# A change to a kernel

A Trainium2 kernel in raw Bass. Each change is traced through the code before it is run; then its result is given, and at the end why.

## The inputs

From the reference program:

~~~python
kernel_name = 'mk_vit_tower_d2_tok_img768_r4_787efd'
~~~

The reference program's inputs, by name, type and shape:

~~~text
x: float32 [64, 64, 64, 3]
L0_tok_W: float32 [768, 192]
L0_tok_b: float32 [192]
L0_tok_pos_emb: float32 [16, 192]
L0_attn_W_qkv: float32 [192, 576]
L0_attn_b_qkv: float32 [576]
L0_ffn_phi: float32 [4, 256, 192]
L0_ffn_w1: float32 [4, 192, 768]
L0_ffn_b1: float32 [4, 768]
L0_ffn_w2: float32 [4, 768, 192]
L0_ffn_b2: float32 [4, 192]
L1_attn_qA: float32 [192, 48]
L1_attn_qB: float32 [48, 192]
L1_attn_kA: float32 [192, 48]
L1_attn_kB: float32 [48, 192]
L1_attn_vA: float32 [192, 48]
L1_attn_vB: float32 [48, 192]
L1_attn_o_w: float32 [192, 192]
L1_ffn_Wg: float32 [192, 4]
L1_ffn_bg: float32 [4]
L1_ffn_Wge: float32 [4, 192, 8]
L1_ffn_bge: float32 [4, 8]
L1_ffn_W1: float32 [32, 192, 768]
L1_ffn_b1: float32 [32, 768]
L1_ffn_W2: float32 [32, 768, 192]
L1_ffn_b2: float32 [32, 192]
~~~

## The kernel

This version passes the check below. Parts that the changes do not touch are left out, as marked.

~~~python
import numpy as np
import concourse.bass as bass
from concourse import mybir
from contextlib import ExitStack
F32 = mybir.dt.float32
BF16 = mybir.dt.bfloat16
U32 = mybir.dt.uint32
I32 = mybir.dt.int32
ACT = mybir.ActivationFunctionType
ALU = mybir.AluOpType
AX = mybir.AxisListType
P = 128
IMAGES, PATCHES, D = 64, 16, 192
TOKENS = IMAGES * PATCHES
TILES = TOKENS // P
TILE_IMAGES = P // PATCHES
KD, NKD = 96, 2
PATCH_CHUNKS = 768 // P
EPS = 1e-5
BIG = float(2.0 ** 100)
SLOT_E, SLOTS, HID = 4, 256, 768
ALL_SLOTS = SLOT_E * SLOTS
SLOT_CHUNKS = ALL_SLOTS // P
HC = HID // P
HALF = HID // 2
# ... lines 26 to 31 stand in the diff
MOE_TILES = (TOPK * TOKENS + EXPERTS * (P - 1)) // P
LANE_BITS = 7
class Chain:
    def __init__(self, eng, sem, base=0, turn=None):
        self.eng, self.sem, self.base, self.n, self.turn = eng, sem, base, 0, turn
    def after(self, ins):
        self.n += 1
        ins.then_inc(self.sem, 1)
        self.eng.wait_ge(self.sem, self.base + self.n)
        if self.turn is not None:
            self.eng.sem_inc(self.turn, 1)
class Scope(ExitStack):
    ended = []
    def __init__(self, nc, stage):
        super().__init__()
        self.nc, self.stage = nc, stage
    def sb(self, name, shape, dt=F32):
        return self.enter_context(self.nc.sbuf_tensor(f"{self.stage}_{name}", shape, dt))
    def ps(self, name, shape, dt=F32):
        return self.enter_context(self.nc.psum_tensor(f"{self.stage}_{name}", shape, dt))
    def sem(self, name):
        sem = self.nc.alloc_semaphore(f"{self.stage}_{name}")
        Scope.ended.append(sem)
        return sem
    @staticmethod
    def retire(nc):
        nc.clear_and_free_semaphores(Scope.ended)
        nc.all_engine_barrier()
        Scope.ended = []
    def block(self):
        return self.enter_context(self.nc.Block())
def keep_busy(pe, g, bank, products):
    for _ in range(products):
        pe.matmul(bank[:, 0:P], g.ident[:], g.ident[:], start=True, stop=True)
def embed(nc, g, xT, tokW, pos_rows, tok_b_rows):
    with Scope(nc, "emb") as s:
        x_sb = s.sb("x", [P, PATCH_CHUNKS, TOKENS])
        w_sb = s.sb("w", [P, PATCH_CHUNKS, D])
        pos = s.sb("pos", [P, D])
        tokb = s.sb("tokb", [P, D])
        acc = [s.ps(f"acc{i}", [P, 512]) for i in range(TILES)]
        w_in = [s.sem(f"w_in{j}") for j in range(PATCH_CHUNKS)]
        rows_in, bias_ready, acc_ready, h_done = (s.sem(n) for n in ("rows_in", "bias_ready", "acc_ready", "h_done"))
        block = s.block()
        @block.sync
        def _(sp):
            for j in range(PATCH_CHUNKS):
                sp.dma_start(w_sb[:, j, :], tokW[:, j, :]).then_inc(w_in[j], 16)
                sp.dma_start(x_sb[:, j, :], xT[:, j, :]).then_inc(w_in[j], 16)
            sp.dma_start(g.phi[:], g.d_phi).then_inc(g.phi_in, 16)
            sp.dma_start(g.w1[:], g.d_w1).then_inc(g.w1_in, 16)
            sp.dma_start(g.w2[:], g.d_w2).then_inc(g.w2_in, 16)
        @block.scalar
        def _(act):
            act.dma_start(g.ident[:], g.d_ident).then_inc(g.ident_in, 16)
            act.dma_start(pos[:], pos_rows).then_inc(rows_in, 16)
            act.dma_start(tokb[:], tok_b_rows).then_inc(rows_in, 16)
        @block.tensor
        def _(pe):
            pe.wait_ge(g.ident_in, 16)
            keep_busy(pe, g, acc[-1], 6)
            for j in range(PATCH_CHUNKS):
                pe.wait_ge(w_in[j], 32)
                for i in range(TILES):
                    mm = pe.matmul(acc[i][:, 0:D], x_sb[:, j, i * P:(i + 1) * P], w_sb[:, j, :],
                                   start=(j == 0), stop=(j == PATCH_CHUNKS - 1))
                    if j == PATCH_CHUNKS - 1:
                        mm.then_inc(acc_ready, 1)
        @block.vector
        def _(dve):
            dve.wait_ge(rows_in, 32)
            dve.tensor_tensor(pos[:], pos[:], tokb[:], ALU.add).then_inc(bias_ready, 1)
            dve.wait_ge(bias_ready, 1)
            for i in range(TILES):
                dve.wait_ge(acc_ready, i + 1)
                dve.tensor_tensor(g.h[:, i, :], acc[i][:, 0:D], pos[:], ALU.add).then_inc(h_done, 1)
            dve.wait_ge(h_done, TILES)
def layernorm(nc, g, stage, banks=None, loads=(), loaded=None):
    with Scope(nc, stage) as s:
# ... lines 111 to 114 left out
        stats_ready, mv_ready, step, var_ready, sd_ready, xn_ready, t_ready, xnT_done = (
# ... lines 116 to 142 left out
        def _(pe):
            pe.wait_ge(g.ident_in, 16)
            keep_busy(pe, g, psT[-1], 16)
            for i in range(TILES):
                pe.wait_ge(xn_ready, i + 1)
                for k in range(NKD):
                    at = (i % 2 * NKD + k) * P
                    tr = pe.transpose(psT[i // 2][0:KD, at:at + P], g.xn[:, i, k * KD:(k + 1) * KD], g.ident[:])
                tr.then_inc(t_ready, 1)
        @block.scalar
        def _(act):
            act.wait_ge(var_ready, 1)
            act.activation(sd[:], ve[:], ACT.Sqrt).then_inc(sd_ready, 1)
            for j in range(TILES // 2):
                act.wait_ge(t_ready, 2 * j + 2)
                for k in range(NKD):
                    src = psT[j][0:KD, :].rearrange("p (i k c) -> p i k c", i=2, k=NKD)[:, :, k, :]
                    dst = g.xnT[:, k, 2 * j * P:(2 * j + 2) * P].rearrange("p (i c) -> p i c", i=2)
                    act.activation(dst, src, ACT.Copy).then_inc(xnT_done, 1)
HEADS_U = 6
KEYS_DEEP = 3
class Attend:
# ... lines 165 to 181 left out
    def scores(self, pe, u, operands):
# ... lines 183 to 186 left out
        for b in range(2):
            q, k = operands(u, b)
            mm = pe.matmul(self.sc[u % 2][:, b, 0:3 * P], q, k, start=True, stop=True)
        mm.then_inc(self.sc_ready, 1)
    def transposes(self, pe, u):
# ... lines 192 to 194 left out
        for hd in range(HEADS_U):
            tr = pe.transpose(self.pt[hd // 4][:, (hd % 4) * P:(hd % 4 + 1) * P], self.prob[:, u % 2, hd, :], self.g.ident[:])
# ... lines 197 to 238 left out
def attention0(nc, g, a):
    DH, GH = 16, 6
# ... lines 241 to 248 left out
        w_in, qk_ready, qk_done, v_ready, v_done, step = (
            s.sem(n) for n in ("w_in", "qk_ready", "qk_done", "v_ready", "v_done", "step"))
# ... lines 251 to 332 left out
            def finish(u):
                i, grp = u // 2, u % 2
                hs = g.h[:, i, grp * 96:(grp + 1) * 96]
                dve.wait_ge(t.av_ready, u + 1)
                dve.tensor_tensor(o[:, u % 2, :].rearrange("p (h d) -> p h d", h=GH),
                                  t.av[u % 2][:, 0:GH * DH].rearrange("p (h d) -> p h d", h=GH),
                                  t.rinv[:, u % 2, :].unsqueeze(2).to_broadcast([P, GH, DH]), ALU.mult).then_inc(t.av_done, 1)
                dve.wait_ge(t.av_done, u + 1)
                c.after(dve.tensor_tensor(hs, hs, o[:, u % 2, :], ALU.add))
# ... lines 342 to 353 left out
def attention1(nc, g, a):
    DH, GH, RANK = 32, 3, 48
# ... lines 356 to 358 left out
    with Scope(nc, "at1") as s:
# ... lines 360 to 368 left out
        w_in, rot_ready, low_ready, low_done, qk_ready, cs_done, rope_done, v_ready, v_done, oT_ready, o_ready, prob_ready, step = (
            s.sem(n) for n in ("w_in", "rot_ready", "low_ready", "low_done", "qk_ready", "cs_done", "rope_done", "v_ready",
                               "v_done", "oT_ready", "o_ready", "prob_ready", "step"))
# ... lines 372 to 385 left out
        parts = [(x, grp, half) for x in range(2) for grp in range(2) for half in range(2)]
# ... lines 387 to 470 left out
        def _(dve):
            c = Chain(dve, step)
            dve.wait_ge(w_in, 16 * len(loads))
            for x in range(2):
                src = wb[:, x, :].rearrange("p (h r d) -> p h r d", h=HEADS_U, r=2)
                dst = wr[:, x, :].rearrange("p (h r d) -> p h r d", h=HEADS_U, r=2)
                dve.tensor_scalar(dst[:, :, 0, :], src[:, :, 1, :], -1.0, None, ALU.mult).then_inc(rot_ready, 1)
                dve.tensor_copy(dst[:, :, 1, :], src[:, :, 0, :]).then_inc(rot_ready, 1)
            for n, (x, grp, half) in enumerate(parts):
                dst = (t.qT[0:KD] if x == 0 else t.kT[:])[:, grp, half * 512:(half + 1) * 512]
# ... lines 481 to 487 left out
            def finish(u):
                dve.wait_ge(o_ready, u + 1)
                dve.tensor_tensor(g.h[:, u, :], g.h[:, u, :], t.av[u % 2][:, 256:256 + D], ALU.add).then_inc(t.av_done, 1)
# ... lines 491 to 509 left out
def slot_weights(nc, g, CT, Dn, zn):
    with Scope(nc, "slw") as s:
# ... lines 512 to 520 left out
            s.sem(n) for n in ("step", "cl_ready", "lg_ready", "cmax_ready", "cexp_ready", "rz_ready", "cw_ready", "tp_ready",
                               "ct_done", "dl_ready", "dsub_ready", "dexp_ready", "dsum_ready", "dn_done"))
        block = s.block()
        def chunks(bank):
# ... lines 525 to 532 left out
        def _(pe):
            pe.wait_ge(g.phi_in, 16)
            def transposed(bank, src, ready):
                for c in range(SLOT_CHUNKS):
                    tr = pe.transpose(chunks(bank)[:, c, :], src[:, c * P:(c + 1) * P], g.ident[:])
                tr.then_inc(ready, 1)
            def logits(i):
                if i >= 2:
                    pe.wait_ge(lg_ready, i - 1)
                for half in range(2):
                    for k in range(NKD):
                        mm = pe.matmul(cl[:, i % 2, half, :], g.xnT[:, k, i * P:(i + 1) * P],
# ... lines 545 to 548 left out
            for i in range(TILES + 1):
# ... lines 550 to 554 left out
                if i >= 1:
                    pe.wait_ge(cw_ready, i)
# ... lines 557 to 562 left out
        def _(act):
            def leave(i):
                act.wait_ge(cl_ready, i + 1)
                if i >= 2:
                    act.wait_ge(dl_ready, i - 1)
                    act.wait_ge(cmax_ready, i - 1)
                act.activation(lg[:, i % 2, :].rearrange("p (a c) -> p a c", a=2), cl[:, i % 2], ACT.Copy).then_inc(lg_ready, 1)
            leave(0)
            for i in range(TILES + 1):
# ... lines 572 to 581 left out
                if i < TILES:
                    act.wait_ge(rz_ready, i + 1)
                    act.activation(ex[:, b, :], ex[:, b, :], ACT.Copy, scale=rz[:, b:b + 1]).then_inc(cw_ready, 1)
                if i >= 1:
                    act.wait_ge(tp_ready, i)
                    act.activation(tile(CT, i - 1), chunks(tp), ACT.Copy).then_inc(ct_done, 1)
                if i < TILES:
                    act.wait_ge(dsub_ready, i + 1)
                    act.activation(tile(Dn, i), tile(Dn, i), ACT.Exp).then_inc(dexp_ready, 1)
        @block.vector
        def _(dve):
# ... lines 593 to 603 left out
            for i in range(TILES):
# ... lines 605 to 609 left out
                dve.wait_ge(cexp_ready, SLOT_E * (i + 1))
                c.after(dve.tensor_reduce(zsum[:, b:b + 1], ze[:, b, :], AX.X, ALU.add))
                dve.reciprocal(rz[:, b:b + 1], zsum[:, b:b + 1]).then_inc(rz_ready, 1)
                if i + 1 < TILES:
                    maximum(i + 1)
                dve.wait_ge(rz_ready, i + 1)
                c.after(dve.tensor_scalar(zn[:, i, :], ze[:, b, :], rz[:, b:b + 1], None, ALU.mult))
                if i >= 1:
                    sums(i - 1)
            sums(TILES - 1)
        @block.gpsimd
        def _(pool):
            for i in range(TILES):
# ... lines 623 to 633 stand in the diff
        b_in, step, g_ready, one, rest1, two, three, b_done, g_out = (
# ... lines 635 to 650 stand in the diff
        @block.tensor
        def _(pe):
            pe.wait_ge(g.w1_in, 16)
# ... lines 654 to 680 stand in the diff
        @block.vector
        def _(dve):
            c = Chain(dve, step)
            dve.wait_ge(b_in, 16)
            c.after(dve.tensor_copy(bp[:, 0, :], b1f[:, 0, :]))
            c.after(dve.tensor_tensor(b1f[:, 1, :], b1f[:, 0, :], bp[:, 0, :], ALU.subtract))
            c.after(dve.tensor_copy(bp[:, 1, :], b1f[:, 1, :]))
            dve.tensor_tensor(bp[:, 2, :], b1f[:, 1, :], bp[:, 1, :], ALU.subtract).then_inc(b_done, 1)
# ... lines 689 to 900 stand in the diff
                                                  zn[:, bass.ds(t, 1), e:e + 1].rearrange("p o e -> p (o e)"),
                                                  acc[:], ALU.mult, ALU.add)
# ... lines 903 to 940 stand in the diff
    SETS = TILES * G1 + TILES
    LOWEST = float(np.finfo(np.float32).min)
    with Scope(nc, "rte") as s:
        wg = s.sb("wg", [KD, NKD, G1 + EXPERTS])
        bg = s.sb("bg", [P, G1 + EXPERTS])
        tri, ones = s.sb("tri", [P, P]), s.sb("ones", [P, P])
        tri32 = s.sb("tri32", [P, EXPERTS, EXPERTS])
        steps = s.sb("steps", [P, TILES])
        lane, tile_lane = s.sb("lane", [P, P]), s.sb("tile_lane", [P, MOE_TILES])
# ... lines 950 to 965 left out
        part = s.sb("part", [P, 2, 2, TILES, G1])
        gate = s.sb("gate", [P, 2, 2, TILES])
        both = s.sb("both", [P, SETS, E1])
# ... lines 969 to 972 left out
        cnt, need, base, incl = (s.sb(n, [P, EXPERTS]) for n in ("cnt", "need", "base", "incl"))
# ... lines 974 to 976 left out
        val_ready, mask_ready, tile_ready, row_in_ready = (s.sem(n) for n in ("val_ready", "mask_ready", "tile_ready", "row_in_ready"))
        quarter = TILES * TOPK // 4
        c_in, lg_ready, ones_ready, diff_ready, exp_ready, sel_ready, pos_ready, in_ready, step = (
            s.sem(n) for n in ("c_in", "lg_ready", "ones_ready", "diff_ready", "exp_ready", "sel_ready", "pos_ready",
                               "in_ready", "step"))
        xn_out, row_ready, owner_ready, owner_out, slot_done = (
            s.sem(n) for n in ("xn_out", "row_ready", "owner_ready", "owner_out", "slot_done"))
# ... lines 984 to 990 left out
        def _(sp):
            sp.dma_start(xn_dram.rearrange("(i p) d -> p i d", p=P), g.xn[:]).then_inc(xn_out, 16)
            sp.wait_ge(xn_out, 16)
# ... lines 994 to 1002 left out
        def _(pe):
            pe.wait_ge(c_in, 16 * len(loads))
            for i in range(TILES):
                for k in range(NKD):
                    mm = pe.matmul(ps_lg[:, i * 36:(i + 1) * 36], g.xnT[:, k, i * P:(i + 1) * P], wg[:, k, :],
                                   start=(k == 0), stop=(k == NKD - 1))
            mm.then_inc(lg_ready, 1)
# ... lines 1010 to 1013 left out
            pe.matmul(ps_cnt[:, 0:EXPERTS], ones[:], cum[:, TILES, :], start=True, stop=True).then_inc(pos_ready, 1)
            pe.wait_ge(owner_ready, 1)
            pe.matmul(ps_cnt[0:1, P:P + MOE_TILES], owner[:], g.ident[:, 0:MOE_TILES], start=True, stop=True).then_inc(owner_out, 1)
            for n in range(TILES * TOPK):
# ... lines 1018 to 1020 left out
                mm = pe.matmul(ps_row[:, 0:2 * MOE_TILES], in_lane[:, n, :], row_in[:, n].rearrange("p a t -> p (a t)"), start=(n == 0), stop=(n == TILES * TOPK - 1))
# ... lines 1022 to 1027 left out
        def _(dve):
# ... lines 1029 to 1098 left out
            for n in range(0, TILES * TOPK, quarter):
                at = slice(n, n + quarter)
# ... lines 1101 to 1114 left out
def expert_tiles(nc, g, a, rt, xn_dram, y_dram):
    DEEP = 3
    ROUNDS = MOE_TILES // DEEP
    with Scope(nc, "ext") as s:
        w1 = s.sb("w1", [KD + 1, DEEP, NKD, HID])
        w2 = s.sb("w2", [P, DEEP, HC, D])
        b2 = s.sb("b2", [P, DEEP, D])
        x = s.sb("x", [P, DEEP, D])
        xT = s.sb("xT", [KD + 1, DEEP, NKD, P])
        H = s.sb("H", [P, DEEP, HC, P])
        y = s.sb("y", [P, DEEP, D])
        xi, yi = ([s.sb(f"{n}{i}", [P, 1], U32) for i in range(DEEP)] for n in ("xi", "yi"))
        hp = [s.ps(f"hp{i}", [P, 2, 512]) for i in range(DEEP)]
        xp, yp = s.ps("xp", [P, 512]), s.ps("yp", [P, 512])
        xi_ready, yi_ready, xp_ready, xT_done, hid_ready, gelu_done, y_ready, y_done, consts, turn = (
            s.sem(n) for n in ("xi_ready", "yi_ready", "xp_ready", "xT_done", "hid_ready", "gelu_done", "y_ready",
                               "y_done", "consts", "turn"))
        w1_in, w2_in, x_in, y_out = ([s.sem(f"{n}{i}") for i in range(DEEP)] for n in ("w1_in", "w2_in", "x_in", "y_out"))
        block = s.block()
        def program(eng, tile):
            for p in range(DEEP):
                tile(p, p, 0, True, False)
            with eng.Fori(1, ROUNDS - 1) as r:
                for p in range(DEEP):
                    tile(DEEP * r + p, p, r, False, False)
            for p in range(DEEP):
                tile(DEEP * (ROUNDS - 1) + p, p, ROUNDS - 1, False, True)
# ... lines 1142 to 1155 left out
        def _(pe):
            pe.wait_ge(consts, 1)
            def transpose_x(t, p, r):
# ... lines 1159 to 1161 left out
                for k in range(NKD):
                    tr = pe.transpose(xp[0:KD, k * P:(k + 1) * P], x[:, p, k * KD:(k + 1) * KD], g.ident[:])
                tr.then_inc(xp_ready, 1)
            def up(t, p, r, first):
# ... lines 1166 to 1169 left out
                for c in range(HC):
                    for k in range(NKD):
                        rows = KD + k
                        mm = pe.matmul(hp[p][:, c // 3, (c % 3) * P:(c % 3 + 1) * P], w1[0:rows, p, k, c * P:(c + 1) * P],
                                       xT[0:rows, p, k, :], start=(k == 0), stop=(k == NKD - 1))
                mm.then_inc(hid_ready, 1)
            def down(t, p, r):
                pe.wait_ge(w2_in[p], 32 * r + 32)
                pe.wait_ge(gelu_done, t + 1)
                if not isinstance(t, int) or t > 0:
                    pe.wait_ge(y_done, t)
                for c in range(HC):
                    mm = pe.matmul(yp[:, 0:D], H[:, p, c, :], w2[:, p, c, :], start=(c == 0), stop=(c == HC - 1))
                mm.then_inc(y_ready, 1)
# ... lines 1184 to 1233 left out
        def _(pool):
            def gather(t, p):
                pool.wait_ge(xi_ready, t + 1)
                pool.sem_inc(turn, 1)
                pool.indirect_dma_start(out=x[:, p, :], out_offset=None, in_=xn_dram,
                                        in_offset=bass.IndirectOffsetOnAxis(ap=xi[p][:], axis=0)).then_inc(x_in[p], 16)
            def scatter(t, p, r, first):
                pool.wait_ge(yi_ready, t + 1)
                pool.wait_ge(y_done, t + 1)
                if not first:
                    pool.wait_ge(y_out[(p - 1) % DEEP], 16 * (r + (p - 1) // DEEP) + 16)
                pool.sem_inc(turn, 1)
# ... lines 1246 to 1259 left out
            pool.wait_ge(turn, 2 * MOE_TILES)
def combine(nc, g, rt, y_dram, out):
    with Scope(nc, "cmb") as s:
        rows = s.sb("rows", [P, TILES, TOPK, D])
        row_in = [s.sem(f"row_in{i}") for i in range(TILES)]
        h_step = [s.sem(f"h_step{i}") for i in range(TILES)]
        by_choice = y_dram[0:TOPK * TOKENS].rearrange("(k i p) d -> i p k d", k=TOPK, i=TILES)
        block = s.block()
        def load(eng, i):
            eng.dma_start(rows[:, i], by_choice[i]).then_inc(row_in[i], 16)
# ... lines 1270 to 1274 left out
        def _(dve):
            for i in range(0, TILES, 2):
                dve.wait_ge(row_in[i], 16)
                dve.wait_ge(row_in[i + 1], 16)
                for k in range(TOPK):
                    for j in (i, i + 1):
                        if k > 0:
                            dve.wait_ge(h_step[j], k)
                        dve.scalar_tensor_tensor(g.h[:, j, :], rows[:, j, k, :], rt.gate[:, j, k:k + 1], g.h[:, j, :],
                                                 ALU.mult, ALU.add).then_inc(h_step[j], 1)
        @block.sync
        def _(sp):
            for i in range(0, TILES, 2):
                load(sp, i)
            for i in range(TILES):
                sp.wait_ge(h_step[i], TOPK)
                sp.dma_start(out[i * P:(i + 1) * P, :], g.h[:, i, :]).then_inc(g.out_done, 16)
            sp.wait_ge(g.out_done, 16 * TILES)
def routed_moe(nc, g, a, out):
    with Scope(nc, "rmoe") as s:
# ... lines 1295 to 1298 left out
        xn_dram = nc.dram_tensor("xn", (TOKENS, D), F32).ap()
        y_dram = nc.dram_tensor("y_by_choice", (TOPK * TOKENS + P, D), F32).ap()
        route(nc, g, a, rt, xn_dram)
        expert_tiles(nc, g, a, rt, xn_dram, y_dram)
        combine(nc, g, rt, y_dram, out)
def build(nc, a, out):
    Scope.ended = []
    with Scope(nc, "vit") as s:
        g = Globals()
        g.h = s.sb("h", [P, TILES, D])
# ... lines 1309 to 1324 stand in the diff
def layouts(x, L0_tok_W, L0_tok_b, L0_tok_pos_emb, L0_attn_W_qkv, L0_attn_b_qkv, L0_ffn_phi, L0_ffn_w1, L0_ffn_b1,
            L0_ffn_w2, L0_ffn_b2, L1_attn_qA, L1_attn_qB, L1_attn_kA, L1_attn_kB, L1_attn_vA, L1_attn_vB, L1_attn_o_w,
            L1_ffn_Wg, L1_ffn_bg, L1_ffn_Wge, L1_ffn_bge, L1_ffn_W1, L1_ffn_b1, L1_ffn_W2, L1_ffn_b2):
    c = np.ascontiguousarray
    kd = lambda w: c(np.asarray(w).reshape(NKD, KD, -1).transpose(1, 0, 2))
    rows = lambda v: c(np.broadcast_to(np.asarray(v).reshape(1, -1), (P, np.asarray(v).size)))
    x = np.asarray(x)
    patches = x.reshape(IMAGES, 4, 16, 4, 16, 3).transpose(0, 1, 3, 2, 4, 5).reshape(TOKENS, 768)
    a = {}
    a["xT"] = c(patches.T.reshape(PATCH_CHUNKS, P, TOKENS).transpose(1, 0, 2))
    a["tokW"] = c(np.asarray(L0_tok_W).reshape(PATCH_CHUNKS, P, D).transpose(1, 0, 2))
    a["pos_rows"] = c(np.tile(np.asarray(L0_tok_pos_emb), (TILE_IMAGES, 1)))
    a["tok_b_rows"] = rows(L0_tok_b)
    a["ident"] = np.eye(P, dtype=np.float32)
    a["wqkv"] = kd(L0_attn_W_qkv)
    bq = np.asarray(L0_attn_b_qkv)
    a["bqk"] = c(bq[0:2 * D].reshape(4, KD).T)
    a["bv_rows"] = rows(bq[2 * D:])
    p = np.arange(KD)
    a["head_mask0"] = (p[:, None] // 16 == np.arange(6)[None, :]).astype(np.float32)
    a["head_mask1"] = (p[:, None] // 32 == np.arange(3)[None, :]).astype(np.float32)
    q = np.arange(P)
    a["mask_q"] = c(np.tile(np.concatenate([
        (q[None, :] // PATCHES == np.arange(8)[:, None]), (q[None, :] % PATCHES == np.arange(16)[:, None])
    ]).astype(np.float32), (1, TILES)))
    mk = np.concatenate([(q[None, :] // PATCHES != np.arange(8)[:, None]),
                         (q[None, :] % PATCHES > np.arange(16)[:, None])]).astype(np.float32) * np.float32(-BIG)
    a["mask_k"] = c(np.broadcast_to(mk[:, None, :], (24, 6, P)))
# ... lines 1353 to 1359 stand in the diff
    both[:, :rank], both[:, 64:] = np.asarray(L1_attn_qA), np.asarray(L1_attn_kA)
    a["qkA"] = kd(both)
    a["qkB"] = np.zeros((64 + rank, 2, D), np.float32)
    a["qkB"][:rank, 0], a["qkB"][64:, 1] = np.asarray(L1_attn_qB), np.asarray(L1_attn_kB)
    a["vA"], a["vB"] = kd(L1_attn_vA), c(np.asarray(L1_attn_vB))
    a["o_w"] = kd(L1_attn_o_w)
    hd = 32
    inv = np.float32(1.0) / np.float32(10000.0) ** (np.arange(0, hd, 2, dtype=np.float32) / np.float32(hd))
    fr = np.outer(np.arange(PATCHES, dtype=np.float32), inv).astype(np.float32)
    emb = np.concatenate([fr, fr], -1)
    table = lambda f: c(np.tile(f(emb).astype(np.float32).T, (3, 512 // PATCHES)))
    a["cosT"], a["sinT"] = table(np.cos), table(np.sin)
    a["wgate"] = kd(np.concatenate([np.asarray(L1_ffn_Wg), np.asarray(L1_ffn_Wge).transpose(1, 0, 2).reshape(D, EXPERTS)], 1))
    a["bgate_rows"] = rows(np.concatenate([np.asarray(L1_ffn_bg), np.asarray(L1_ffn_bge).reshape(-1)]))
# ... lines 1374 to 1399 left out
~~~

## The check

Each version is built for the chip and then run in the instruction-level simulator with its race detector on. The run must end, and the outputs must be finite and agree with the reference within bounds. A version can fail by a data race, a semaphore race, a deadlock, NaN or inf, wrong values, a read of memory that it has not written, or a refusal by the build. The simulator fills memory that was never written with NaN and refuses most reads of bytes that still belong to an earlier tile. The race detector takes semaphore waits and drains, with what follows from them, as order. Queue order serves between TensorE's matmuls and transposes, except in the row-tile case below; on another engine it does not order a compute instruction's write after an earlier compute instruction's read, whatever the distance. It also counts as data races, when nothing orders them, two engines on one PSUM bank and 32-partition quadrant, reads included; two matmuls from different row tiles of one tiling mode into one bank and quadrant; and two Pool instructions in which different Q7 cores both read or both write the same 16 partitions, the cores being counted from each operand's start partition. A wait on an engine's compute instruction covers its earlier compute instructions. Most reads of SBUF or PSUM bytes last written under another tensor's name are refused, padding included.

## Change 1, to the kernel above

~~~diff
--- before.py
+++ after.py
@@ -26,6 +26,8 @@
 PAIRS = ((0, 0), (0, 1), (0, 2), (1, 0), (1, 1), (2, 0))
 PROWS = len(PAIRS) * PATCHES
 BROWS = PROWS + 3
+G_PIECES, D_PIECES = tuple(k for k, _ in PAIRS), tuple(k for _, k in PAIRS)
+G_STORED = 16 * (2 * 3 + len(PAIRS))
 G1, E1 = 4, 8
 EXPERTS = G1 * E1
 TOPK = 4
@@ -623,11 +625,12 @@
                 pool.wait_ge(dsum_ready, i + 1)
                 pool.tensor_tensor(by_image(tile(Dn, i)), by_image(tile(Dn, i)), spread(dsum[:, i % 2]), ALU.mult).then_inc(dn_done, 1)
             pool.wait_ge(dn_done, TILES)
-def hidden_pieces(nc, g, b1, g_dram, b_dram):
+def hidden_pieces(nc, g, Dn, b1, g_dram, d_dram, b_dram):
     WIDE = SLOT_E * HID
+    ALL = WIDE + ALL_SLOTS
     with Scope(nc, "hid") as s:
-        gp = s.sb("gp", [P, 2, 3, WIDE], BF16)
-        rest = s.sb("rest", [P, 2, HID])
+        gp = s.sb("gp", [P, 2, 3, ALL], BF16)
+        rest = s.sb("rest", [P, 2, ALL_SLOTS])
         b1f = s.sb("b1f", [P, 2, WIDE // P])
         bp = s.sb("bp", [P, 3, WIDE // P], BF16)
         gps = [s.ps(f"gps{i}", [P, 2, 512]) for i in range(4)]
@@ -635,16 +638,23 @@
             s.sem(n) for n in ("b_in", "step", "g_ready", "one", "rest1", "two", "three", "b_done", "g_out"))
         out_done = g.g_out
         block = s.block()
-        steps = [(i, e) for i in range(TILES) for e in range(SLOT_E)]
+        STEPS = SLOT_E + 1
+        steps = [(i, e) for i in range(TILES) for e in range(STEPS)]
+        def half_of(e):
+            return 512 if e == 0 else HALF
         @block.sync
         def _(sp):
             sp.dma_start(b1f[:, 0, :], b1).then_inc(b_in, 16)
             sp.wait_ge(b_done, 1)
             sp.dma_start(b_dram.rearrange("k (p c) -> p k c", p=P), bp[:]).then_inc(g_out, 16)
             for i in range(TILES):
+                sp.wait_ge(three, STEPS * i + 1)
+                for row, k in enumerate(D_PIECES):
+                    dst = d_dram[i * TILE_IMAGES:(i + 1) * TILE_IMAGES, row * PATCHES:(row + 1) * PATCHES, :]
+                    sp.dma_start(dst, gp[:, i % 2, k, WIDE:]).then_inc(out_done[i % 2], 16)
                 for half in range(2):
                     at = slice(half * WIDE // 2, (half + 1) * WIDE // 2)
-                    sp.wait_ge(three, SLOT_E * i + 2 * half + 2)
+                    sp.wait_ge(three, STEPS * i + 2 * half + 3)
                     for k in range(3):
                         sp.dma_start(g_dram[k, i * P:(i + 1) * P, at], gp[:, i % 2, k, at]).then_inc(out_done[i % 2], 16)
             sp.wait_ge(g_out, 16)
@@ -654,27 +664,32 @@
             for n, (i, e) in enumerate(steps):
                 if n >= 4:
                     pe.wait_ge(rest1, n - 3)
-                for half in range(2):
-                    for k in range(NKD):
-                        at = e * HID + half * HALF
-                        mm = pe.matmul(gps[n % 4][:, half, 0:HALF], g.xnT[:, k, i * P:(i + 1) * P],
-                                       g.w1[:, k, at:at + HALF], start=(k == 0), stop=(k == NKD - 1))
+                if e == 0:
+                    for c in range(SLOT_CHUNKS):
+                        mm = pe.transpose(gps[n % 4][:, c // 4, (c % 4) * P:(c % 4 + 1) * P], Dn[:, c, i * P:(i + 1) * P], g.ident[:])
+                else:
+                    for half in range(2):
+                        for k in range(NKD):
+                            at = (e - 1) * HID + half * HALF
+                            mm = pe.matmul(gps[n % 4][:, half, 0:HALF], g.xnT[:, k, i * P:(i + 1) * P],
+                                           g.w1[:, k, at:at + HALF], start=(k == 0), stop=(k == NKD - 1))
                 mm.then_inc(g_ready, 1)
         def piece(buf, k, e):
-            return gp[:, buf, k, e * HID:(e + 1) * HID].rearrange("p (a c) -> p a c", a=2)
-        def halves(x):
-            return x.rearrange("p (a c) -> p a c", a=2)
+            at = slice(WIDE, ALL) if e == 0 else slice((e - 1) * HID, e * HID)
+            return gp[:, buf, k, at].rearrange("p (a c) -> p a c", a=2)
+        def left(n, e):
+            return rest[:, n % 2, 0:2 * half_of(e)].rearrange("p (a c) -> p a c", a=2)
         @block.scalar
         def _(act):
             def second(n):
                 i, e = steps[n]
                 act.wait_ge(rest1, n + 1)
-                act.activation(piece(i % 2, 1, e), halves(rest[:, n % 2, :]), ACT.Copy).then_inc(two, 1)
+                act.activation(piece(i % 2, 1, e), left(n, e), ACT.Copy).then_inc(two, 1)
             for n, (i, e) in enumerate(steps):
                 act.wait_ge(g_ready, n + 1)
                 if i >= 2:
-                    act.wait_ge(out_done[i % 2], 96 * (i // 2))
-                act.activation(piece(i % 2, 0, e), gps[n % 4][:, :, 0:HALF], ACT.Copy).then_inc(one, 1)
+                    act.wait_ge(out_done[i % 2], G_STORED * (i // 2))
+                act.activation(piece(i % 2, 0, e), gps[n % 4][:, :, 0:half_of(e)], ACT.Copy).then_inc(one, 1)
                 if n >= 1:
                     second(n - 1)
             second(len(steps) - 1)
@@ -689,212 +704,168 @@
             def third(n):
                 i, e = steps[n]
                 dve.wait_ge(two, n + 1)
-                dve.tensor_tensor(piece(i % 2, 2, e), halves(rest[:, n % 2, :]), piece(i % 2, 1, e), ALU.subtract).then_inc(three, 1)
+                dve.tensor_tensor(piece(i % 2, 2, e), left(n, e), piece(i % 2, 1, e), ALU.subtract).then_inc(three, 1)
             for n, (i, e) in enumerate(steps):
                 dve.wait_ge(one, n + 1)
                 if n >= 2:
                     dve.wait_ge(three, n - 1)
-                dve.tensor_tensor(halves(rest[:, n % 2, :]), gps[n % 4][:, :, 0:HALF], piece(i % 2, 0, e), ALU.subtract).then_inc(rest1, 1)
+                dve.tensor_tensor(left(n, e), gps[n % 4][:, :, 0:half_of(e)], piece(i % 2, 0, e), ALU.subtract).then_inc(rest1, 1)
                 if n >= 1:
                     third(n - 1)
             third(len(steps) - 1)
-def slot_experts(nc, g, CT, Dn, zn, b2_rows, g_dram, b_dram):
-    TP = TILE_IMAGES // 2
+def slot_experts(nc, g, CT, zn, b2_rows, g_dram, d_dram, b_dram):
+    OPS, WIDTH = 6, 1024
+    BLOCKS = HID // 32
+    BODY = 2 * TILE_IMAGES
+    LOADS = len(PAIRS) + 1
+    ORDER = [0, 2, 4, 6, 1, 3, 5, 7]
     with Scope(nc, "sle") as s:
-        UT = s.sb("UT", [P, HC, SLOT_E, TILE_IMAGES, PATCHES])
-        H = s.sb("H", [P, 8, HID])
         G = s.sb("G", [BROWS, 2, SLOT_E * HID], BF16)
-        dp = s.sb("dp", [P, 2, SLOT_CHUNKS, BROWS], BF16)
-        rest = s.sb("rest", [P, 2, SLOT_CHUNKS, PATCHES])
         dT = s.sb("dT", [BROWS, 2, ALL_SLOTS], BF16)
         cw = s.sb("cw", [P, 2, SLOT_CHUNKS, 2 * PATCHES])
-        U = s.sb("U", [P, HID])
         b2 = s.sb("b2", [P, SLOT_E, D])
         acc = s.sb("acc", [P, D])
-        identb = s.sb("identb", [P, P], BF16)
+        UT = s.sb("UT", [P, 2, BLOCKS, P])
+        H = s.sb("H", [P, 2, SLOT_CHUNKS * HID])
         hp = [s.ps(f"hp{i}", [P, 2, 512]) for i in range(2)]
         up = s.ps("up", [P, 2, 512])
-        dps = s.ps("dps", [P, 1024], BF16)
-        tps = s.ps("tps", [P, 512])
-        b_in, consts, identb_ready, turn, step, pstep, pieces_ready, cw_ready, dps_ready, dT_ready, hid_ready, gelu_done, mix_done, \
-            u_ready, ut_ready, ut_done, y_ready, y_done = (s.sem(n) for n in (
-                "b_in", "consts", "identb_ready", "turn", "step", "pstep", "pieces_ready", "cw_ready", "dps_ready", "dT_ready", "hid_ready",
-                "gelu_done", "mix_done", "u_ready", "ut_ready", "ut_done", "y_ready", "y_done"))
+        yps = s.ps("yps", [P, 512])
+        b_in, cw_zero, ones, cw_ready, hid_ready, gelu_done, mix_done, ut_done, y_ready, y_done, turn, step = (
+            s.sem(n) for n in ("b_in", "cw_zero", "ones", "cw_ready", "hid_ready", "gelu_done", "mix_done", "ut_done",
+                               "y_ready", "y_done", "turn", "step"))
         g_in = [s.sem(f"g_in{i}") for i in range(2)]
-        cw_zero = s.sem("cw_zero")
         block = s.block()
-        G_STORED = 16 * 3 * 2 * TILES // 2
-        ORDER = [0, 2, 4, 6, 1, 3, 5, 7]
-        BEFORE = [[], [(1, 0)], [], [(1, 1)], [], [], [], []]
-        OWN = [[], [], [], [], [], [(0, 0)], [], [(0, 1)]]
-        POOL_STEPS = 5
-        def program(eng, pair):
-            pair(0, None, True, 0, None)
-            with eng.Fori(1, TP) as j:
-                pair(j, None, False, j, None)
-            with eng.Fori(1, TILES) as t:
-                pair(TP * t, t - 1, False, 0, None)
-                with eng.Fori(1, TP) as j:
-                    pair(TP * t + j, None, False, j, t)
+        def parts(k):
+            out = []
+            for j in range(2):
+                at, end = WIDTH * k + 512 * j, WIDTH * k + 512 * (j + 1)
+                while at < end:
+                    q = at // HID
+                    to = min(end, (q + 1) * HID)
+                    out.append((j, at - (end - 512), ORDER[q], at - q * HID, to - at))
+                    at = to
+            return out
+        def program(eng, image):
+            for m in range(BODY):
+                image(m, m, 0, True)
+            with eng.Fori(1, IMAGES // BODY) as r:
+                for m in range(BODY):
+                    image(BODY * r + m, m, r, False)
         @block.sync
         def _(sp):
             sp.dma_start(b2[:].rearrange("p e d -> p (e d)"), b2_rows).then_inc(b_in, 16)
             for p in range(2):
                 sp.dma_start(G[PROWS:BROWS, p, :], b_dram).then_inc(b_in, 16)
-            sp.wait_ge(g.g_out[0], G_STORED)
-            def pair(r, prev, first, j, tile):
-                if prev is not None:
-                    sp.wait_ge(g.g_out[1], G_STORED)
-                for p in range(2):
-                    n = 2 * r + p
-                    if not first:
-                        sp.wait_ge(hid_ready, 8 * n - 8)
-                    row = 0
-                    for k, copies in ((0, 3), (1, 2), (2, 1)):
-                        src = g_dram[k, bass.ds(n * PATCHES, PATCHES), :]
-                        for c in range(copies):
-                            sp.dma_start(G[row:row + PATCHES, p, :], src).then_inc(g_in[p], 16)
-                            row += PATCHES
-            program(sp, pair)
+            sp.wait_ge(g.g_out[0], G_STORED * TILES // 2)
+            def image(n, m, r, first):
+                p = m % 2
+                if first and m == TILE_IMAGES:
+                    sp.wait_ge(g.g_out[1], G_STORED * TILES // 2)
+                if not (first and m < 2):
+                    sp.wait_ge(hid_ready, OPS * (n - 1))
+                sp.dma_start(dT[0:PROWS, p, :], d_dram[bass.ds(n, 1)].rearrange("o r c -> (o r) c")).then_inc(g_in[p], 16)
+                for row, k in enumerate(G_PIECES):
+                    sp.dma_start(G[row * PATCHES:(row + 1) * PATCHES, p, :], g_dram[k, bass.ds(n * PATCHES, PATCHES), :]).then_inc(g_in[p], 16)
+            program(sp, image)
         @block.gpsimd
         def _(pool):
-            pool.memset(dp[:, :, :, PROWS:], 1.0).then_inc(consts, 1)
-            pool.wait_ge(consts, 1)
+            pool.memset(dT[PROWS:BROWS], 1.0).then_inc(ones, 1)
             pool.wait_ge(cw_zero, 1)
-            def pieces(n, p, first, image):
-                c = Chain(pool, pstep, base=POOL_STEPS * n, turn=turn)
-                if not first:
-                    pool.wait_ge(dps_ready, n - 1)
+            def image(n, m, r, first):
+                p = m % 2
+                if not (first and m < 2):
+                    pool.wait_ge(mix_done, 4 * n - 4)
                     pool.sem_inc(turn, 1)
-                q = PATCHES
-                src = Dn[:, :, bass.ds(image * PATCHES, PATCHES)]
-                d = dp[:, p]
-                c.after(pool.tensor_copy(d[:, :, 0:q], src))
-                c.after(pool.tensor_tensor(rest[:, p], src, d[:, :, 0:q], ALU.subtract))
-                c.after(pool.tensor_copy(d[:, :, q:2 * q], rest[:, p]))
-                c.after(pool.tensor_tensor(d[:, :, 2 * q:3 * q], rest[:, p], d[:, :, q:2 * q], ALU.subtract))
-                c.after(pool.tensor_copy(d[:, :, 3 * q:5 * q], d[:, :, 0:2 * q]))
-                pool.tensor_copy(d[:, :, 5 * q:6 * q], d[:, :, 0:q]).then_inc(pieces_ready, 1)
-            def pair(r, prev, first, j, tile):
-                for p in range(2):
-                    n = 2 * r + p
-                    pieces(n, p, first, n)
-                    if not first:
-                        pool.wait_ge(mix_done, 4 * n - 4)
-                        pool.sem_inc(turn, 1)
-                    pool.tensor_copy(cw[:, p, :, p * PATCHES:(p + 1) * PATCHES], CT[:, :, bass.ds(n * PATCHES, PATCHES)]).then_inc(cw_ready, 1)
-            program(pool, pair)
-            pieces(IMAGES, 0, False, IMAGES - 1)
+                pool.tensor_copy(cw[:, p, :, p * PATCHES:(p + 1) * PATCHES], CT[:, :, bass.ds(n * PATCHES, PATCHES)]).then_inc(cw_ready, 1)
+            program(pool, image)
+            pool.wait_ge(turn, IMAGES - 2)
         @block.tensor
         def _(pe):
             pe.wait_ge(b_in, 48)
-            pe.wait_ge(identb_ready, 1)
+            pe.wait_ge(ones, 1)
             pe.wait_ge(g.w2_in, 16)
-            def transpose_pieces(n, p, chunks):
-                if chunks[0] == 0:
-                    pe.wait_ge(pieces_ready, n + 1)
-                    pe.wait_ge(dT_ready, n)
-                for c in chunks:
-                    tr = pe.transpose(dps[0:BROWS, c * P:(c + 1) * P], dp[:, p, c, :], identb[:])
-                if chunks[-1] == SLOT_CHUNKS - 1:
-                    tr.then_inc(dps_ready, 1)
-            def mix(n, p, r, grp, half):
-                pe.wait_ge(gelu_done, 8 * n + 4 * grp + 4)
-                if half == 0 and grp == 0:
+            def hidden(n, p, k, start):
+                if not (start and k < 2):
+                    pe.wait_ge(gelu_done, OPS * n + k - 1)
+                for j, off, c, at, width in parts(k):
+                    mm = pe.matmul(hp[k % 2][:, j, off:off + width], dT[:, p, c * P:(c + 1) * P],
+                                   G[:, p, (c // 2) * HID + at:(c // 2) * HID + at + width], start=True, stop=True)
+                mm.then_inc(hid_ready, 1)
+            def mix(n, p, grp, pair, first_pair):
+                pe.wait_ge(gelu_done, OPS * n + 3 * grp + 3)
+                if grp == 0:
                     pe.wait_ge(cw_ready, n + 1)
-                if p == 0 and grp == 0 and not (isinstance(r, int) and r == 0):
-                    pe.wait_ge(u_ready, 2 * r - 1 + half)
-                for e in range(SLOT_E):
-                    mm = pe.matmul(up[32 * e:32 * e + 32, half, 0:HALF], cw[:, p, 2 * e + grp, :],
-                                   H[:, 4 * grp + e, half * HALF:(half + 1) * HALF],
-                                   start=(p == 0 and grp == 0), stop=(p == 1 and grp == 1))
-                mm.then_inc(mix_done, 1)
-            def transpose_u(r, part):
-                pe.wait_ge(u_ready, 2 * r + part + 1)
-                pe.wait_ge(ut_done, 2 * r + part + 1)
-                for c in range(3):
-                    at = (3 * part + c) * P
-                    tr = pe.transpose(tps[:, c * P:(c + 1) * P], U[:, at:at + P], g.ident[:])
-                tr.then_inc(ut_ready, 1)
-            def down(t):
-                pe.wait_ge(ut_done, 2 * TP * (t + 1) + 1)
-                for e in range(SLOT_E):
-                    for c in range(HC):
-                        mm = pe.matmul(tps[:, 0:D], UT[:, c, e, :, :], g.w2[:, e * HC + c, :],
-                                       start=(e == 0 and c == 0), stop=(e == SLOT_E - 1 and c == HC - 1))
-                mm.then_inc(y_ready, 1)
-            def pair(r, prev, first, j, tile):
-                for p in range(2):
-                    n = 2 * r + p
-                    start = first and p == 0
-                    if start:
-                        transpose_pieces(0, 0, range(SLOT_CHUNKS))
-                    pe.wait_ge(dT_ready, n + 1)
-                    pe.wait_ge(g_in[p], 96 * r + 96)
-                    for q in range(SLOT_CHUNKS):
-                        c = ORDER[q]
-                        if not (start and q < 2):
-                            pe.wait_ge(gelu_done, 8 * n + q - 1)
-                        for half in range(2):
-                            at = (c // 2) * HID + half * HALF
-                            mm = pe.matmul(hp[q % 2][:, half, 0:HALF], dT[:, p, c * P:(c + 1) * P],
-                                           G[:, p, at:at + HALF], start=True, stop=True)
-                        mm.then_inc(hid_ready, 1)
-                        if not start:
-                            for grp, half in BEFORE[q]:
-                                mix(n - 1, 1 - p, r - 1 + p, grp, half)
-                        for grp, half in OWN[q]:
-                            mix(n, p, r, grp, half)
-                        if q in (2, 4):
-                            transpose_pieces(n + 1, 1 - p, range(2 * q - 4, 2 * q))
-                        if q == (6, 0)[p] and not first:
-                            if tile is not None and p == 0:
-                                pe.wait_ge(y_done, tile)
-                            transpose_u(r - 1, p)
-                        if q == 6 and prev is not None and p == 1:
-                            down(prev)
-            program(pe, pair)
-            for grp, half in sum(BEFORE, []):
-                mix(IMAGES - 1, 1, IMAGES // 2 - 1, grp, half)
-            transpose_u(IMAGES // 2 - 1, 0)
-            transpose_u(IMAGES // 2 - 1, 1)
-            down(TILES - 1)
+                for half in range(2):
+                    if p == 0 and grp == 0 and not first_pair:
+                        pe.wait_ge(ut_done, 2 * pair - 1 + half)
+                    for e in range(SLOT_E):
+                        at = (4 * grp + e) * HID + half * HALF
+                        mm = pe.matmul(up[32 * e:32 * e + 32, half, 0:HALF], cw[:, p, 2 * e + grp, :], H[:, p, at:at + HALF],
+                                       start=(p == 0 and grp == 0), stop=(p == 1 and grp == 1))
+                    mm.then_inc(mix_done, 1)
+            def down(tile, par, blocks):
+                if blocks[0] == 0:
+                    pe.wait_ge(ut_done, 8 * tile + 8)
+                    if not isinstance(tile, int) or tile > 0:
+                        pe.wait_ge(y_done, tile)
+                for b in blocks:
+                    mm = pe.matmul(yps[:, 0:D], UT[:, par, b, :], g.w2[:, b, :], start=(b == 0), stop=(b == BLOCKS - 1))
+                if blocks[-1] == BLOCKS - 1:
+                    mm.then_inc(y_ready, 1)
+            def image(n, m, r, first):
+                p = m % 2
+                start = first and m == 0
+                j = m % TILE_IMAGES
+                def down_part(which):
+                    if 1 <= j <= 6 and not (first and m < TILE_IMAGES):
+                        tile = 2 * r + m // TILE_IMAGES - 1
+                        at = 4 * (j - 1) + 2 * which
+                        down(tile, (m // TILE_IMAGES - 1) % 2, range(at, at + 2))
+                if start:
+                    pe.wait_ge(g_in[0], 16 * LOADS)
+                else:
+                    pe.wait_ge(g_in[p], 16 * LOADS * (BODY // 2 * r + m // 2 + 1))
+                for which in range(2):
+                    hidden(n, p, 3 * which, start)
+                    hidden(n, p, 3 * which + 1, start)
+                    if not start:
+                        mix(n - 1, 1 - p, which, BODY // 2 * r + (m - 1) // 2, first and m <= 2)
+                    hidden(n, p, 3 * which + 2, start)
+                    down_part(which)
+            program(pe, image)
+            for grp in range(2):
+                mix(IMAGES - 1, 1, grp, IMAGES // 2 - 1, False)
+            down(TILES - 1, (TILES - 1) % 2, range(BLOCKS))
         @block.scalar
         def _(act):
             for k in range(2):
-                act.wait_ge(g.g_out[k], G_STORED)
-            def pair(r, prev, first, j, tile):
-                for p in range(2):
-                    n = 2 * r + p
-                    for q in range(SLOT_CHUNKS):
-                        act.wait_ge(hid_ready, 8 * n + q + 1)
-                        grp = q // 4
-                        if q % 4 == 0 and not (first and p == 0):
-                            act.wait_ge(mix_done, 4 * n + 2 * grp - 2)
-                        act.activation(H[:, q, :].rearrange("p (a c) -> p a c", a=2), hp[q % 2][:, :, 0:HALF],
-                                       ACT.Gelu_apprx_tanh).then_inc(gelu_done, 1)
-            program(act, pair)
+                act.wait_ge(g.g_out[k], G_STORED * TILES // 2)
+            def image(n, m, r, first):
+                p = m % 2
+                for k in range(OPS):
+                    act.wait_ge(hid_ready, OPS * n + k + 1)
+                    if k % 3 == 0 and not (first and m < 2):
+                        act.wait_ge(mix_done, 4 * n - 6 + 2 * (k // 3))
+                    act.activation(H[:, p, WIDTH * k:WIDTH * (k + 1)], hp[k % 2][:].rearrange("p a c -> p (a c)"),
+                                   ACT.Gelu_apprx_tanh).then_inc(gelu_done, 1)
+            program(act, image)
         @block.vector
         def _(dve):
             dve.memset(cw[:], 0.0).then_inc(cw_zero, 1)
-            dve.tensor_copy(identb[:], g.ident[:]).then_inc(identb_ready, 1)
-            dve.sem_inc(ut_done, 1)
             FIN = 4
-            def leave_pieces(n, p):
-                dve.wait_ge(dps_ready, n + 1)
-                dve.tensor_copy(dT[:, p, :], dps[0:BROWS, :]).then_inc(dT_ready, 1)
-            def leave_u(r, half):
-                dve.wait_ge(mix_done, 8 * r + 7 + half)
-                dve.tensor_copy(U[:, half * HALF:(half + 1) * HALF], up[:, half, 0:HALF]).then_inc(u_ready, 1)
-            def leave_ut(r, part, j):
-                dve.wait_ge(ut_ready, 2 * r + part + 1)
-                dve.tensor_copy(UT[:, 3 * part:3 * part + 3, :, bass.ds(2 * j, 2), :],
-                                tps[:, 0:3 * P].rearrange("p (c e o n) -> p c e o n", c=3, e=SLOT_E, n=PATCHES)).then_inc(ut_done, 1)
+            def leave(pair, m, r, first):
+                par, j = m // TILE_IMAGES, (m % TILE_IMAGES) // 2
+                for half in range(2):
+                    dve.wait_ge(mix_done, 8 * pair + 7 + half)
+                    if half == 0 and j == 0 and not first:
+                        dve.wait_ge(y_ready, 2 * r + par - 1)
+                    dve.transpose(UT[:, par, half * (BLOCKS // 2):(half + 1) * (BLOCKS // 2), 32 * j:32 * j + 32],
+                                  up[:, half, 0:HALF].rearrange("p (b c) -> p b c", c=32)).then_inc(ut_done, 1)
             def finish(t):
                 c = Chain(dve, step, base=FIN * t)
                 dve.wait_ge(y_ready, t + 1)
                 ht = g.h[:, bass.ds(t, 1), :].rearrange("p o d -> p (o d)")
-                dve.tensor_tensor(acc[:], tps[:, 0:D], ht, ALU.add).then_inc(y_done, 1)
+                dve.tensor_tensor(acc[:], yps[:, 0:D], ht, ALU.add).then_inc(y_done, 1)
                 dve.wait_ge(y_done, t + 1)
                 for e in range(SLOT_E):
                     op = dve.scalar_tensor_tensor(acc[:] if e < SLOT_E - 1 else ht, b2[:, e, :],
@@ -903,38 +874,26 @@
                     if e < SLOT_E - 1:
                         c.after(op)
                 op.then_inc(step, 1)
-            def pair(r, prev, first, j, tile):
-                if first:
-                    leave_pieces(0, 0)
-                j_before = TP - 1 if prev is not None else j - 1
-                if not first:
-                    leave_u(r - 1, 0)
-                    leave_u(r - 1, 1)
-                leave_pieces(2 * r + 1, 1)
-                if not first:
-                    leave_ut(r - 1, 0, j_before)
-                    leave_ut(r - 1, 1, j_before)
-                leave_pieces(2 * r + 2, 0)
-                if prev is not None:
-                    finish(prev)
+            def image(n, m, r, first):
+                if m % 2 == 0:
+                    return
+                tile = 2 * r + m // TILE_IMAGES
+                if m % TILE_IMAGES == TILE_IMAGES - 1 and not (first and m < TILE_IMAGES):
+                    finish(tile - 1)
+                leave(BODY // 2 * r + m // 2, m, r, first)
             dve.wait_ge(b_in, 48)
-            program(dve, pair)
-            for half in range(2):
-                leave_u(IMAGES // 2 - 1, half)
-            for part in range(2):
-                leave_ut(IMAGES // 2 - 1, part, TP - 1)
+            program(dve, image)
             finish(TILES - 1)
             dve.wait_ge(step, FIN * TILES)
 def soft_moe(nc, g, a):
+    g_dram = nc.dram_tensor("g_pieces", (3, TOKENS, SLOT_E * HID), BF16).ap()
+    d_dram = nc.dram_tensor("d_pieces", (IMAGES, PROWS, ALL_SLOTS), BF16).ap()
+    b_dram = nc.dram_tensor("b_pieces", (3, SLOT_E * HID), BF16).ap()
     with Scope(nc, "smoe") as s:
-        CT = s.sb("CT", [P, SLOT_CHUNKS, TOKENS])
         Dn = s.sb("Dn", [P, SLOT_CHUNKS, TOKENS])
-        zn = s.sb("zn", [P, TILES, SLOT_E])
-        g_dram = nc.dram_tensor("g_pieces", (3, TOKENS, SLOT_E * HID), BF16).ap()
-        b_dram = nc.dram_tensor("b_pieces", (3, SLOT_E * HID), BF16).ap()
-        slot_weights(nc, g, CT, Dn, zn)
-        hidden_pieces(nc, g, a["b1"], g_dram, b_dram)
-        slot_experts(nc, g, CT, Dn, zn, a["b2_rows"], g_dram, b_dram)
+        slot_weights(nc, g, g.CT, Dn, g.zn)
+        hidden_pieces(nc, g, Dn, a["b1"], g_dram, d_dram, b_dram)
+    return g_dram, d_dram, b_dram
 class Globals:
     pass
 def route(nc, g, a, rt, xn_dram):
@@ -1309,16 +1268,21 @@
         g.xn = s.sb("xn", [P, TILES, D])
         g.xnT = s.sb("xnT", [KD, NKD, TOKENS])
         g.ident = s.sb("ident", [P, P])
-        g.phi = s.sb("phi", [KD, NKD, ALL_SLOTS])
-        g.w1 = s.sb("w1", [KD, NKD, SLOT_E * HID])
-        g.w2 = s.sb("w2", [P, SLOT_E * HC, D])
         g.g_out = [nc.alloc_semaphore(f"pieces_out{i}") for i in range(2)]
         g.d_phi, g.d_w1, g.d_w2, g.d_ident = a["phi"], a["w1"], a["w2"], a["ident"]
         g.phi_in, g.w1_in, g.w2_in, g.ident_in, g.out_done = (nc.alloc_semaphore(n) for n in ("phi_in", "w1_in", "w2_in", "ident_in", "out_done"))
-        embed(nc, g, a["xT"], a["tokW"], a["pos_rows"], a["tok_b_rows"])
-        attention0(nc, g, a)
-        layernorm(nc, g, "ln1")
-        soft_moe(nc, g, a)
+        with Scope(nc, "keep") as kept:
+            g.w2 = kept.sb("w2", [P, HID // 32, D])
+            g.CT = kept.sb("CT", [P, SLOT_CHUNKS, TOKENS])
+            g.zn = kept.sb("zn", [P, TILES, SLOT_E])
+            with Scope(nc, "pre") as pre:
+                g.phi = pre.sb("phi", [KD, NKD, ALL_SLOTS])
+                g.w1 = pre.sb("w1", [KD, NKD, SLOT_E * HID])
+                embed(nc, g, a["xT"], a["tokW"], a["pos_rows"], a["tok_b_rows"])
+                attention0(nc, g, a)
+                layernorm(nc, g, "ln1")
+                stored = soft_moe(nc, g, a)
+            slot_experts(nc, g, g.CT, g.zn, a["b2_rows"], *stored)
         Scope.retire(nc)
         attention1(nc, g, a)
         routed_moe(nc, g, a, out)
@@ -1353,7 +1317,7 @@
     a["phi"] = kd(np.asarray(L0_ffn_phi).reshape(ALL_SLOTS, D).T)
     a["w1"] = kd(np.asarray(L0_ffn_w1).transpose(1, 0, 2).reshape(D, SLOT_E * HID))
     a["b1"] = c(np.asarray(L0_ffn_b1).reshape(P, SLOT_E * HID // P))
-    a["w2"] = c(np.asarray(L0_ffn_w2).reshape(SLOT_E * HC, P, D).transpose(1, 0, 2))
+    a["w2"] = c(np.asarray(L0_ffn_w2).reshape(SLOT_E, HID // 32, 32, D).transpose(0, 2, 1, 3).reshape(P, HID // 32, D))
     a["b2_rows"] = rows(L0_ffn_b2)
     rank = np.asarray(L1_attn_qA).shape[1]
     both = np.zeros((D, 64 + rank), np.float32)
~~~

### Trace

1. The hunks, in order.
- Constants: `G_PIECES` = (0,0,0,1,1,2), `D_PIECES` = (0,1,2,0,1,0), `G_STORED` = 16·(6+6) = 192. PROWS = 96, BROWS = 99.
- `hidden_pieces`: `gp` widens to ALL = 4096 and `rest` to 1024. There are 5 steps per tile; step e=0 transposes `Dn` into `gps`. Six stores per tile go to `d_dram` on `out_done`. The waits on `three` are renumbered.
- `slot_experts`: `dp`, `rest`, `U`, `identb`, `dps`, `tps` go. `H` becomes [P,2,6144], `UT` [P,2,24,128], and `yps` is new. `dT` is loaded by DMA, with its rows 96:99 set by a Pool memset. `UT` is filled by `dve.transpose`. The loop has BODY = 16 images.
- `soft_moe`, `build`: new scopes "keep" (`w2`, `CT`, `zn`) and "pre" (`phi`, `w1`).
- `layouts`: `w2` rows become (expert, hidden mod 32).

2. Counts in `hidden_pieces`. Step n = 5i+e. The `d_dram` stores wait `three >= 5i+1`, the count of step (i,0). Half 0 waits 5i+3 (e=2, experts 0 and 1), half 1 waits 5i+5. Each tile adds 12·16 = 192 to `out_done[i % 2]`. ACT overwrites buffer i%2 after `G_STORED * (i // 2)`; i=2 needs 192, which is all stores of tile 0.
Could tile 2's stores fill that count? They wait on `three`, which follows ACT's write, so no. The total per semaphore is 4·192 = 768, and `G_STORED * TILES // 2` = 768.

3. PSUM and `rest` in the same stage. The transposes write `gps[n % 4][:, c // 4, ...]`, 512 fp32 per bank, after `rest1 >= n - 3`; that DVE read followed `one`, so ACT's read is covered too. `left(n)` is rewritten after `three >= n - 1`, which followed `two`. The store source is 128 partitions × 1024, the destination 8 images × 16 rows × 1024: the token order agrees.

4. Loads in `slot_experts`. Image n issues 7 DMAs, 112 per image on `g_in[p]`. PE waits 112·(8r + m//2 + 1): n=2 needs 224, n=63 needs 112·32. SP overwrites buffer p after `hid_ready >= 6(n-1)`, the last hidden step of image n−2. That also keeps two images from sharing the count. Tiles 0 and 1 are gated by `g_out[0]` and, at m=8, `g_out[1]`. The memset of `dT[96:99]` starts at partition 96, as one Pool instruction, and PE waits on `ones`. The piece pairing (G row k, D row k') follows PAIRS on both sides.

5. `parts(k)`. For k=0: columns 0–512 and 512–768 are q=0, 768–1024 are q=1 with off 256. For k=5: 5120–5376 is q=6, the rest q=7. No part crosses a bank. Each has start and stop set and nothing accumulates, so the cleared bits do no harm. Group 0 is columns 0–3072, k=0..2, and `mix` waits `gelu_done >= 6n+3grp+3`. `hp[k % 2]` is rewritten after `6n+k-1`, the Gelu of two steps before.

6. `mix_done`. Image n yields counts 4n+1..4n+4. ACT rewrites `H[:, p]` at k=0 after 4n−6 = 4(n−2)+2 (group 0 of n−2) and at k=3 after 4n−4. Pool rewrites `cw[:, p]` after 4n−4. `leave(pair)` waits 8·pair+7+half, the group-1 halves of image 2·pair+1. The two halves of `up` are separate banks, so DVE reads bank 0 while PE writes bank 1.
The pair index: `mix(n-1)` has p=0 when m is odd, pair = 8r+(m−1)//2. It waits `ut_done >= 2·pair−1+half`, which is the leave of pair−1. `first and m <= 2` skips only m=1 with p=0. Each expert writes its own quadrant, so the start flags clear disjoint regions.

7. Is there a cycle between PE and DVE? `leave(pair)` stands at odd m and needs mixes that PE issues in image 2·pair+2. `down(tile)` runs in images j=1..6 of the next tile, 4 blocks each, blocks 0..23. Its first part waits `ut_done >= 8·tile+8`; leave of pair 4·tile+3 needs mixes issued at j=0, earlier in PE's stream. It waits `y_done >= tile`: `finish(tile-1)` runs on DVE at j=7 of that tile, before that leave. `finish(0)` at m=15 needs `y_ready >= 1`, from m=14. The tail mixes, leave(31), `down(7)` and `finish(7)` chain in order, and `finish` runs for 0..6 in the loop plus 7. No cycle appears.

8. Overwrite of `UT`. The line is `if half == 0 and j == 0 and not first: dve.wait_ge(y_ready, 2 * r + par - 1)`. For r=1, par=0 (tile 2) it needs 1, `down(0)` complete. For par=1 (tile 3) it needs 2, `down(1)`. In the first round both parities are first writes. The yps group stays open across other matmuls, but those write other banks: hp 4, up 2, yps 1, 7 banks in all.

9. `dve.transpose`. The Trainium skill page "VectorE: DVE Perf Modes" states that it transposes 32×32 blocks only. Quadrant e holds 32 pair tokens × 32 hidden columns per block, so `UT` partition 32e+h, block b, column 32j+token. That matches `w2` row (e,h), block b. All 128 columns of each block are written by j=0..3. The source is PSUM and the output is strided; the Trainium skill does not say whether the builder accepts this form.

10. DVE neighbours in `finish`. The removed `leave_*` instructions used to stand between finishes. The last operation of `finish(t)` reads `acc`, increments `step` to 4t+4, and no wait follows. `finish(t+1)` opens with `dve.tensor_tensor(acc[:], yps...)`, a write after that read. Is it ordered? It waits `y_ready >= t+2`, from `down(t+1)`, which waited `ut_done >= 8(t+1)+8`. That leave is a DVE instruction later than `finish(t)` (for t=0, leave(7) directly follows it), and a wait covers earlier instructions of the engine. The same wait orders the `yps` rewrite. Closed.

11. Pool. `turn` gains 62 increments and the end waits 62. The last `cw` copy is covered through `cw_ready`. Successive copies have a semaphore wait on `mix_done` between them from n=2, but images 0 and 1 do not; both operands start at partition 0, so each core keeps its own partitions.

12. Space per partition in `slot_experts`: G 12, dT 4, cw 2, b2 3, acc 0.75, UT 24, H 48, w2 18, CT 32, zn small, h 6, xn 6, xnT 8 KiB: about 165 KiB. In `hidden_pieces`: gp 48, rest 8, Dn 32, CT 32, w2 18, phi 8, w1 24, globals 21: about 191 KiB. `CT` now lives through `embed` (about 30 KiB more, fits), `attention0` and `layernorm`; those allocations are left out. In `slot_weights` the live set is unchanged.

13. Weighing. Every count and reuse traced closes on a printed wait. The riskiest new access is the `dve.transpose` from `up` into `UT`, ordered by `mix_done >= 8 * pair + 7 + half`, by the `ut_done` wait in `mix`, and by the `y_ready` wait. What remains is a possible refusal at build, of that transpose, of the longer loop body, or of space in `attention0`. The forecast is a pass.

Verdict before the run: it passes the check (chance of passing: 66 in 100).

### Result

The version failed with a data race.

~~~text
RaceCondition: Serialization hazard (Pool instruction with Q7 core 0 writing SBUF partitions 96-111 then Pool instruction with Q7 core 6 writing SBUF partitions 96-111): the earlier instruction is Pool instruction #62 and engine Pool is only synchronized with Pool instructions through #61 when the current instruction issues; two Q7 cores both reading, or both writing, the same 16 SBUF partitions at the same time can corrupt data and hang the Pool engine (seen on trn2 hardware). Make the Pool engine wait for the earlier instruction's completion before it issues the current one.
Earlier instruction:
I-3360 :  PL Memset out=[dt.bfloat16@sle_dT_set+196608:[[2048, 3], [1, 2048]]] mode=Const constant=16256  update:S[sle_ones]++1
Current instruction:
I-3362 :  PL TensorCopy wait:S[sle_cw_zero]>=1 out=[dt.float32@sle_cw_set:[[512, 128], [32, 8], [1, 16]]] in=[dt.float32@keep_CT_set:[[8192, 128], [1024, 8], [1, 16]]]  update:S[sle_cw_ready]++1
~~~

## Trying a fix

The message pairs Pool instruction #62, the memset of `dT[PROWS:BROWS]`, with the `tensor_copy` of image 0 into `cw`. The memset starts at partition 96, so counted from that start core 0 writes partitions 96-98, inside the block 96-111. The copy starts at partition 0 and spans 128, so core 6 writes 96-111. Between them stands only `pool.wait_ge(cw_zero, 1)`, which DVE's memset releases; Pool is synchronized only through #61. The change removed the wait on `consts` and put the memset at partition 96, counting it on `ones`, for which only PE waits. A repair is to make Pool wait for that completion before its first copy. One wait on `ones` does so, and the later copies all start at partition 0. Apart from the same memset with the copy of image 1, which the same wait covers, no other printed Pool pair shows this slip.

~~~diff
--- before.py
+++ after.py
@@ -771,4 +771,5 @@
         def _(pool):
             pool.memset(dT[PROWS:BROWS], 1.0).then_inc(ones, 1)
+            pool.wait_ge(ones, 1)
             pool.wait_ge(cw_zero, 1)
             def image(n, m, r, first):
~~~

The wait holds Pool until the memset has completed, so core 0's write precedes core 6's. `ones` rises once, from the instruction just before, so neither PE's wait nor this one can block, and no count or space changes. What remains is a fault hidden behind this early stop: the strided `dve.transpose` out of `up`, the PE and DVE counts in the loop, or wrong values. The counts recheck cleanly, so a pass is likelier. Chance of passing: 83 in 100.

The patched version passed the check.

The pass confirms that Pool's own wait on `ones` orders the memset before the first copy, and that the accesses the forecast feared, the `dve.transpose` among them, satisfy the check; the patched version was not run on a chip. It cures the fault. The line gives up only the overlap of the memset with the first `cw` copy, once per run, and leaves the rest of the change intact. The printed code shows no other place to mend.

## Why change 1 failed

Where different Q7 cores both read or both write the same 16 partitions in two Pool instructions, Pool must have waited for the earlier one's completion before it issues the later, and the cores are counted from each operand's start partition. The wait on `cw_zero` stood between the two but says nothing of the memset on Pool. The check states the rule, the message adds that the hazard was seen on trn2 hardware, and it holds although the two tensors share no byte. The Trainium skill page "GPSIMD Engine Reference" agrees that consecutive Pool instructions are no barrier between cores. Before the change, the memset of `dp` started at partition 0 and `pool.wait_ge(consts, 1)` followed it.

The trace in hindsight. Step 4 wrote: "The memset of `dT[96:99]` starts at partition 96, as one Pool instruction, and PE waits on `ones`." It noted the start partition, then checked only the reader on PE and did not ask whether Pool itself needed a wait. Step 11 compared copy with copy ("both operands start at partition 0, so each core keeps its own partitions") and did not set the memset beside the first copy. Step 1 did not list the removed `pool.wait_ge(consts, 1)`. Step 13 then concluded "What remains is a possible refusal at build", which was false: the unordered memset and copy on Pool remained.

The diff prints that removal next to the new memset, and the check's text gives the counting rule, so the fault could be read off before the run.

The semaphore counts of steps 2 to 8 and 10 recount correctly, as do the 62 `turn` increments and, to within about 1 KiB, the totals of step 12 (about 164 KiB where the trace has 165, and 191 KiB). The refusals feared in step 13 did not occur in the patched version.

To carry over. When a change alters the start partition of a Pool operand, or drops a wait that ordered two Pool instructions, count the Q7 cores from each operand's start partition for that instruction and its Pool neighbours. Where different cores both read or both write the same 16 partitions, even of different tensors, look for a wait or drain on Pool between them that covers the earlier instruction's completion: a wait on its own semaphore, or one on a count that can be reached only after it completed.
